# Output projection of the attention layer reorganised: chunks 1 and 2 in one full accumulation, chunks 0 and 3 split, and the window schedule and second-FFN placement adjusted

A Trainium2 kernel in raw Bass for eight cores, reviewed for correctness before it was run.

## The reference

~~~python
import numpy as np
import jax
import jax.numpy as jnp
def _softmax(x, axis=-1):
    return jax.nn.softmax(x, axis=axis)
def _gelu(x):
    return jax.nn.gelu(x, approximate=True)
def _silu(x):
    return jax.nn.silu(x)
def _sigmoid(x):
    return jax.nn.sigmoid(x)
def _layernorm(x, axis=-1, eps=1e-5):
    m = jnp.mean(x, axis=axis, keepdims=True)
    v = jnp.var(x, axis=axis, keepdims=True)
    return (x - m) / jnp.sqrt(v + eps)
def _scatter_add(tgt, idx, src, axis=0):
    return tgt.at[idx].add(src)
def _segment_sum(src, seg, n):
    return jax.ops.segment_sum(src, seg, n)
kernel_name = 'mk_macaron_d1_jaxref_1024_a3c2a1'
def setup_inputs(seed: int = 0):
    np.random.seed(seed)
    _w = jnp.asarray
    def _L0_attn_setup():
        import jax, jax.numpy as jnp
        import numpy as np
        import math
        N_HEADS, D_HEAD, D_MODEL = (16, 64, 1024)
        B, S = (4, 2048)
        NEG_MASK = -100000.0
        key = jax.random.key(seed)
        ks = jax.random.split(key, 9)
        bound = math.sqrt(6.0 / (D_MODEL + D_HEAD))
        def w(k):
            return jax.random.uniform(k, (N_HEADS, D_MODEL, D_HEAD), jnp.float32, -bound, bound)
        return {'x': jax.random.normal(ks[0], (B, S, D_MODEL), jnp.float32), 'Q_w': w(ks[1]), 'Q_b': jnp.zeros((N_HEADS, D_HEAD), jnp.float32), 'K_w': w(ks[2]), 'K_b': jnp.zeros((N_HEADS, D_HEAD), jnp.float32), 'V_w': w(ks[3]), 'V_b': jnp.zeros((N_HEADS, D_HEAD), jnp.float32), 'O_w': jax.random.uniform(ks[4], (N_HEADS, D_HEAD, D_MODEL), jnp.float32, -bound, bound), 'O_b': jnp.zeros((D_MODEL,), jnp.float32)}
    _L0_attn_in = _L0_attn_setup()
    def _L0_ffn_setup():
        import jax, jax.numpy as jnp
        import numpy as np
        D_MODEL, D_FF, RANK = (1024, 4096, 256)
        B, S = (4, 4096)
        key = jax.random.key(seed)
        ks = jax.random.split(key, 7)
        return {'x': jax.random.normal(ks[0], (B, S, D_MODEL), dtype=jnp.float32), 'U1': jax.random.normal(ks[1], (D_MODEL, RANK), dtype=jnp.float32) * 0.02, 'V1': jax.random.normal(ks[2], (RANK, D_FF), dtype=jnp.float32) * 0.02, 'b1': jnp.zeros((D_FF,), dtype=jnp.float32), 'U2': jax.random.normal(ks[3], (D_FF, RANK), dtype=jnp.float32) * 0.02, 'V2': jax.random.normal(ks[4], (RANK, D_MODEL), dtype=jnp.float32) * 0.02, 'b2': jnp.zeros((D_MODEL,), dtype=jnp.float32)}
    _L0_ffn_in = _L0_ffn_setup()
    _d = {
        "L0_attn_x": _L0_attn_in["x"],
        "L0_attn_Q_w": _L0_attn_in["Q_w"],
        "L0_attn_Q_b": _L0_attn_in["Q_b"],
        "L0_attn_K_w": _L0_attn_in["K_w"],
        "L0_attn_K_b": _L0_attn_in["K_b"],
        "L0_attn_V_w": _L0_attn_in["V_w"],
        "L0_attn_V_b": _L0_attn_in["V_b"],
        "L0_attn_O_w": _L0_attn_in["O_w"],
        "L0_attn_O_b": _L0_attn_in["O_b"],
        "L0_ffn_U1": _L0_ffn_in["U1"],
        "L0_ffn_V1": _L0_ffn_in["V1"],
        "L0_ffn_b1": _L0_ffn_in["b1"],
        "L0_ffn_U2": _L0_ffn_in["U2"],
        "L0_ffn_V2": _L0_ffn_in["V2"],
        "L0_ffn_b2": _L0_ffn_in["b2"],
    }
    _x0 = _d["L0_attn_x"]
    _d["L0_attn_x"] = jax.random.normal(jax.random.fold_in(jax.random.key(seed), 1), (8, 2048, 1024), dtype=_x0.dtype)
    del _x0
    return _d
def reference(L0_attn_x, L0_attn_Q_w, L0_attn_Q_b, L0_attn_K_w, L0_attn_K_b, L0_attn_V_w, L0_attn_V_b, L0_attn_O_w, L0_attn_O_b, L0_ffn_U1, L0_ffn_V1, L0_ffn_b1, L0_ffn_U2, L0_ffn_V2, L0_ffn_b2):
    def _L0_attn_ref(x, Q_w, Q_b, K_w, K_b, V_w, V_b, O_w, O_b):
        import jax, jax.numpy as jnp
        import numpy as np
        import math
        N_HEADS, D_HEAD, D_MODEL = (16, 64, 1024)
        B, S = (4, 2048)
        NEG_MASK = -100000.0
        q = jnp.einsum('bpm,hmd->bphd', x, Q_w) + Q_b
        k = jnp.einsum('bpm,hmd->bphd', x, K_w) + K_b
        v = jnp.einsum('bpm,hmd->bphd', x, V_w) + V_b
        logits = jnp.einsum('bqhd,bkhd->bhqk', q, k) / math.sqrt(D_HEAD)
        s = logits.shape[-1]
        causal = jnp.triu(jnp.ones((s, s), dtype=bool), k=1)
        logits = jnp.where(causal, NEG_MASK, logits)
        scores = jax.nn.softmax(logits, axis=-1)
        attn = jnp.einsum('bhqk,bkhd->bqhd', scores, v)
        return jnp.einsum('bqhd,hdm->bqm', attn, O_w) + O_b
    def _L0_ffn_ref(x, U1, V1, b1, U2, V2, b2):
        import jax, jax.numpy as jnp
        import numpy as np
        D_MODEL, D_FF, RANK = (1024, 4096, 256)
        B, S = (4, 4096)
        P = jnp.einsum('bsd,dr->bsr', x, U1)
        H = jax.nn.gelu(jnp.einsum('bsr,rf->bsf', P, V1) + b1)
        Q = jnp.einsum('bsf,fr->bsr', H, U2)
        return jnp.einsum('bsr,rd->bsd', Q, V2) + b2
    x = L0_attn_x
    x = x + 0.5 * _L0_ffn_ref(_layernorm(x, axis=-1), L0_ffn_U1, L0_ffn_V1, L0_ffn_b1, L0_ffn_U2, L0_ffn_V2, L0_ffn_b2)
    x = x + _L0_attn_ref(_layernorm(x, axis=-1), L0_attn_Q_w, L0_attn_Q_b, L0_attn_K_w, L0_attn_K_b, L0_attn_V_w, L0_attn_V_b, L0_attn_O_w, L0_attn_O_b)
    x = x + 0.5 * _L0_ffn_ref(_layernorm(x, axis=-1), L0_ffn_U1, L0_ffn_V1, L0_ffn_b1, L0_ffn_U2, L0_ffn_V2, L0_ffn_b2)
    return x
~~~

## The kernel before

This version passed the check below.

Parts that the change does not touch are left out, as marked.

~~~python
import collections
import itertools
import numpy as np
import ml_dtypes
import concourse.bass as bass
import concourse.mybir as mybir
from concourse.bass_utils import run_bass_kernel_spmd
F32 = mybir.dt.float32
BF16 = mybir.dt.bfloat16
AF = mybir.ActivationFunctionType
OP = mybir.AluOpType
AX = mybir.AxisListType
S = 2048
D = 1024
NM = D // 128
NP = 8
RK = 256
DF = 4096
NF = DF // 128
TC = 512
NCH = S // TC
EPS = 1e-5
KB = 1024
C_B1, C_B2, C_QB, C_KB, C_OB, NCOL = 0, 32, 40, 48, 56, 64
class Queue:
    def __init__(self, nc, name):
        self.sem = nc.alloc_semaphore("q_" + name)
# ... lines 28 to 54 left out
class Landing:
    def __init__(self, nc, name):
        self.sem = nc.alloc_semaphore("d_" + name)
# ... lines 58 to 62 left out
def build_nc(debug=()):
    nc = bass.Bass("TRN2", target_bir_lowering=False, dynamic_dma_scratch_size=2048)
    def dram(name, shape, dt=F32, kind="ExternalInput"):
        return nc.dram_tensor(name, shape, dt, kind=kind).ap()
# ... lines 67 to 87 left out
    PE, ACT, DVE, POOL, SP = (Queue(nc, n) for n in ("pe", "act", "dve", "pool", "sp"))
    pos = [2176]
    def region(size):
        o = pos[0]
        pos[0] += size
        assert pos[0] <= 229344, pos[0]
        return o
    def at(name, shape, dt, off):
        return nc.alloc_sbuf_tensor_at(name, [128] + shape, dt, offset=off)
    R_X, R_YB, R_AT = region(64 * KB), region(32 * KB), region(32 * KB)
    R_V, R_QK, R_PT, R_W = region(24 * KB), region(24 * KB), region(8 * KB), region(16 * KB)
    R_SQ, R_RS, R_VAR = region(8 * KB), region(4 * KB), region(4 * KB)
    R_C = region(5 * KB)
    x = at("x", [NCH, NM, TC], F32, R_X)
    yb = at("yb", [NCH, NM, TC], BF16, R_YB)
    attn = at("attn", [NCH, NP, TC], BF16, R_AT)
    sq = at("sq", [NM, TC], BF16, R_SQ)
    rstd = at("rstd", [2, TC], F32, R_RS)
# ... lines 106 to 127 left out
    ps = nc.alloc_psum_tensor("ps", [128, 8, 512], F32)
    bank_free = {b: None for b in range(8)}
    ld_cb, ld_cf, ld_of, ld_cols, ld_vb = (Landing(nc, n) for n in ("cb", "cf", "of", "cols", "vb"))
    t_cb = ld_cb.load(SP, cbf[:, :, :], d_cb)
    ld_x = [[Landing(nc, f"x{c}{i}") for i in range(4)] for c in range(NCH)]
    t_x = [[None] * 4 for _ in range(NCH)]
    def load_x(c, i):
        t_x[c][i] = ld_x[c][i].load(SP, x[:, c, 2 * i:2 * i + 2, :], d_x[c, :, 2 * i:2 * i + 2, :])
# ... lines 136 to 139 left out
    def ln_square(q, i, src, ready, free, buf):
        o, a = buf[:, 2 * i:2 * i + 2, :], src[:, 2 * i:2 * i + 2, :]
        q.need(ready, free)
        if q is ACT:
            return q.do(lambda e: e.activation(o, a, AF.Square))
        return q.do(lambda e: e.tensor_tensor(o, a, a, OP.mult))
# ... lines 146 to 193 left out
    def ffn_v1(F, g):
# ... lines 195 to 198 left out
        PE.run(lambda e: e.matmul(ps[:, b, :], F["v1"][:, fc // 4, 0, 128 * (fc % 4):128 * (fc % 4 + 1)],
                                  F["pb"][:, c % 2, 0, :], start=True, stop=False))
        t = PE.do(lambda e: e.matmul(ps[:, b, :], F["v1"][:, fc // 4, 1, 128 * (fc % 4):128 * (fc % 4 + 1)],
                                     F["pb"][:, c % 2, 1, :], start=False, stop=True))
        if fc == NF - 1:
            F["pb_free"][c % 2] = t
# ... lines 205 to 228 left out
    def ffn_v2(F, c, m, b):
        PE.need(F["t_qm"][c], F["t_v2"], bank_free[b])
        PE.run(lambda e: e.matmul(ps[:, b, :], F["v2"][:, 0, 128 * m:128 * (m + 1)], F["qm"][:, c % 2, 0, :],
                                  start=True, stop=False))
        t = PE.do(lambda e: e.matmul(ps[:, b, :], F["v2"][:, 1, 128 * m:128 * (m + 1)], F["qm"][:, c % 2, 1, :],
                                     start=False, stop=True))
        if m == NM - 1:
            F["qm_free"][c % 2] = t
# ... lines 237 to 241 left out
    def new_ffn(**kw):
        F = dict(t_pb={}, t_gelu={}, t_u2={}, t_qm={}, pb_free=[None, None], qm_free=[None, None],
# ... lines 244 to 250 left out
    NST = 6
# ... lines 252 to 262 left out
    st_n = [0]
    def stage(src):
        i = st_n[0] % NST
        st_n[0] += 1
        SP.need(st_free[i])
        return i, ld_st[i].load(SP, stg[:, i, :], src)
    u1_st = [stage(d_u1[i].rearrange("p c r -> p (c r)")) for i in range(2)]
    for i in range(4):
        load_x(0, i)
# ... lines 272 to 275 left out
    def load_v1u2(j):
        w_in["v1", j] = stage(d_v1[j].rearrange("p a f -> p (a f)"))
        w_in["u2", j] = stage(d_u2[j].rearrange("p c r -> p (c r)"))
    def cast_v1u2(j):
        i, t = w_in["v1", j]
# ... lines 281 to 287 left out
    def load_v2():
        for r in range(2):
            w_in["v2", r] = stage(d_v2[r])
    def center_v2():
        F1["t_v2"], F1["t_v2r"] = [], []
# ... lines 293 to 307 left out
    def center_b2():
        DVE.need(t_b2h)
        t = DVE.do(lambda e: e.tensor_reduce(small[:, 37:38], b2h, AX.X, OP.add))
        PE.need(t, t_of, bank_free[6])
        t = PE.do(lambda e: e.matmul(ps[:, 6, 0:1], onef[:, :], small[:, 37:38], start=True, stop=True))
        DVE.need(t)
        t = DVE.do(lambda e: e.tensor_copy(mb2, ps[:, 6, 0:1]))
# ... lines 315 to 366 left out
    t_mu = {}
    ld_mu = [Landing(nc, f"mu{i}") for i in range(NCH)]
    def keep_mean(c, b, tok):
        DVE.need(tok, st_free[5] if c >= 2 else None)
        t_mu[c] = DVE.do(lambda e: e.tensor_copy(mu[c], ps[:, b, :]))
        bank_free[b] = [bank_free[b], t_mu[c]]
    L = {"sqf": sq_free, ("c", 0): cast0}
# ... lines 374 to 383 left out
    t_b2h = DVE.do(lambda e: e.tensor_scalar(b2h, cols[:, C_B2:C_B2 + 8], 0.5, None, OP.mult))
    t_yb = [None] * NCH
    sq1 = at("sq1", [NM, TC], BF16, R_W + 8 * KB)
    def ln1_prep(c, i):
# ... lines 388 to 400 left out
    def mean_out(c, b):
        PE.need(F1["t_qm"][c], F1["t_v2"], bank_free[b])
        PE.run(lambda e: e.matmul(ps[:, b, :], rmb[:, 0, :], qm[:, c % 2, 0, :], start=True, stop=False))
        t = PE.do(lambda e: e.matmul(ps[:, b, :], rmb[:, 1, :], qm[:, c % 2, 1, :], start=False, stop=True))
        F1["qm_free"][c % 2] = t
        DVE.need(t, F1["t_b2"], [F1["t_xin"][c, m] for m in range(NM)])
# ... lines 407 to 411 left out
    def ln2_tile(c, m, b):
        t = ffn_v2(F1, c, m, b)
        if m % 2:
            def square():
                L.setdefault(("s2", c), []).append(ln_square(ACT, m // 2, x[:, c], t, L["sqf"], sq))
            if c == NCH - 1:
                soon(1500, square)
            else:
# ... lines 420 to 432 left out
    def f1_break(c, banks):
        lo = 0 if c + 1 < NCH else 1
        hi = 2 if c >= 1 else 1
        t = ln_rstd(lo, hi, [L.get(("v", c + 1)), L.get(("v2", c - 1))])
        if c >= 1:
            L["r2", c - 1] = t
        if c + 1 < NCH:
            tk = u1_chunk(F1, c + 1, banks, yb[:, c + 1], None)
            L["u1", c + 1] = tk
# ... lines 442 to 455 left out
    for i in range(4):
        put(0, 18 + i, load_x, 2, i)
        put(1, 5 + i, load_x, 3, i)
    for i, s in enumerate((18, 20, 23, 26)):
        put(0, s, ln1_prep, 1, i)
    put(0, 28, ln1_stat, 1, 5, 6)
# ... lines 462 to 464 left out
    for m in range(NM):
        put(0, 4 + 3 * m, x_center, 0, m)
        for c in range(1, NCH):
            put(c, (0, 1, 2, 5, 8, 11, 20, 21)[m] if c > 1 else (4, 7, 10, 13, 16, 19, 20, 21)[m], x_center, c, m)
    for c in range(1, NCH):
        for m in range(8):
            put(c, (3 if c > 1 else 5) + (3 * m) // 2, ln2_tile, c - 1, m, (7, 5, 6)[m % 3])
        put(c, 15 if c > 1 else 17, mean_out, c - 1, 6)
        put(c, 17 if c > 1 else 18, ln2_stat, c - 1, 7)
        if c + 1 < NCH:
            for i in range(4):
                put(c, 14 + i, ln1_prep, c + 1, i)
# ... lines 477 to 480 left out
    def stream(F, chunks, head=()):
        n = chunks * NF
        for g in range(n + 2):
# ... lines 484 to 487 left out
            if g >= 2:
# ... lines 489 to 491 left out
                if u % NF:
                    ffn_u2(F, u)
        assert not extra, extra.keys()
    ld_sc = [Landing(nc, f"sc{i}") for i in range(4)]
    t_sc = []
# ... lines 497 to 501 left out
    V = [at(f"V{i}", [16, 2, 192], BF16, R_V + 12 * KB * i) for i in range(2)]
    QZ = [at(f"QZ{i}", [2, S], BF16, R_QK + 12 * KB * i) for i in range(2)]
    KM = [at(f"KM{i}", [S], BF16, R_QK + 12 * KB * i + 8 * KB) for i in range(2)]
# ... lines 505 to 510 left out
    LR = [at("LR0", [TC], F32, R_RS + 2 * KB), at("LR1", [TC], F32, R_VAR + 2 * KB)]
# ... lines 512 to 529 left out
    def run_due(upto=None):
        t = now[0] if upto is None else upto
        for a in [a for a in agenda if a[0] <= t]:
            agenda.remove(a)
            a[1]()
    def main_bank():
        ab_n[0] += 1
        return 6 + ab_n[0] % 2
    def side_bank():
        return 6 + (ab_n[0] + 1) % 2
    def w_load(i, src, free=None):
# ... lines 541 to 546 left out
    def qk_proj(p, which, ch, q=DVE, b=None):
        s = (p + 1) % 2
        b = main_bank() if b is None else b
        PE.need(t_w["qk"[which], p], t_yb[ch], bank_free[b])
        t = None
        for k in range(NM):
# ... lines 553 to 557 left out
            else:
                t = PE.do(f)
        if ch == NCH - 1:
            wq_free[which] = t
        if p == 0:
# ... lines 563 to 568 left out
        q.need(t, qk_free[s], t_cols)
        if p == 0 and which == 1:
            q.need(L["mud", 0 if ch < 2 else 1])
        toks = []
        if which == 0:
            for h in range(2):
                r = slice(64 * h, 64 * h + 64)
                toks.append(DVE.do(lambda e, r=r, h=h: e.tensor_scalar(
                    QZ[s][r, h, csl], ps[r, b, :], cols[r, C_QB + p:C_QB + p + 1], None, OP.add)))
        elif q is ACT:
            toks.append(ACT.do(lambda e: e.activation(
                KM[s][:, csl], ps[:, b, :], AF.Identity, bias=cols[:, C_KB + p:C_KB + p + 1])))
# ... lines 581 to 586 left out
        def squares():
            DVE.need(toks, nfree[n] if p or nfree[n] else st_free[3])
            if which == 0:
                for h in range(2):
# ... lines 591 to 601 left out
    def norm(p, which, ch, b=None):
        n, tn = L["n", p, which, ch]
        nsq, nfree = (nsq_b, nsqb_free) if p == 0 else (nsq_a, nsq_free)
        b = side_bank() if b is None else b
        PE.need(tn, bank_free[b])
        t = PE.do(lambda e: e.matmul(ps[:, b, :], blk2, nsq[:, n, :], start=True, stop=True))
        nfree[n] = t
        DVE.need(t)
# ... lines 610 to 628 left out
    def bound_out(p):
        b = side_bank()
        PE.need(L["u", p], bank_free[b], t_cf)
        for h in range(2):
            f = lambda e, h=h: e.matmul(ps[:, b, h:h + 1], sel[:, h, :], ucol[:, 3:4], start=True, stop=True)
            if h == 0:
                PE.run(f)
# ... lines 636 to 662 left out
    def bound0_out(cs):
        b, n = side_bank(), len(cs)
        v = uc0[:, cs[0]:cs[-1] + 1]
        PE.need(L["u0", cs[0]], bank_free[b], t_cf)
        for h in range(2):
            f = lambda e, h=h: e.matmul(ps[:, b, n * h:n * h + n], sel[:, h, :], v, start=True, stop=True)
            if h == 0:
                PE.run(f)
# ... lines 671 to 681 left out
    def v_proj(gr, kt0, b=None):
        b = main_bank() if b is None else b
        PE.need(t_w["v", gr], t_yb[kt0 // 4], bank_free[b])
        for kt in (kt0, kt0 + 1):
# ... lines 686 to 708 left out
    def norm_mid(p, main, which):
        u = 0
        for _ in main:
            yield 1
            u += 1
            if u == 4:
                for w, ch in which:
                    yield from norm(p, w, ch)
    def go(gen):
        for _ in gen:
            pass
# ... lines 720 to 734 left out
    def v_ones(i, k=None):
        POOL.need(st_free, L.get(("v1f", i)))
        v = V[i] if k is None else V[i][:, 4 * k:4 * k + 4]
        t_one.append(POOL.do(lambda e: e.memset(v[:, :, :, 64:128], 1.0)))
    def q_zeros(i):
# ... lines 740 to 774 left out
    put(2, 22, first_stage)
    put(2, 18, lambda: go(qk_proj(0, 0, 0, b=5)))
    put(2, 25, lambda: go(qk_proj(0, 1, 0, b=7)))
    put(2, 27, lambda: go(norm(0, 0, 0, 5)))
    put(2, 28, lambda: go(norm(0, 1, 0, 6)))
    put(2, 29, lambda: go(v_proj(0, 0, 7)))
    put(2, 31, lambda: go(v_proj(0, 2, 5)))
    put(3, 16, lambda: go(qk_proj(0, 0, 1, b=5)))
    put(3, 19, lambda: go(qk_proj(0, 1, 1, b=6)))
    put(3, 21, lambda: go(norm(0, 0, 1, 7)))
    put(3, 23, lambda: go(v_proj(0, 4, 5)))
    put(3, 24, lambda: go(norm(0, 1, 1, 6)))
    put(3, 27, bound0, (0, 1))
    put(3, 31, bound0_root, (0, 1))
    vslot_free = [t_one, t_one]
    stream(F1, NCH)
    POOL.need(F1["t_u2"][127], F1["t_gelu"][127])
    q_zeros(0)
    for b in range(3):
        bank_free[b] = [F1["t_gelu"][g] for g in range(125, 128) if g % 3 == b]
    def bridge():
        yield from v_proj(0, 6)
        for m in range(NM):
            if m == 1:
                yield from bound0_out((0, 1))
            ln2_tile(3, m, main_bank())
            yield 1
            yield 1
        mean_out(3, main_bank())
        L["v1f", 1] = [F1["qm_free"][1], L["mud", 2], L["mud", 3]]
        qk_free[0] = [t_z[2:], F1["qm_free"][1]]
        yield 1
        yield 1
        yield from qk_proj(0, 0, 2)
        if len(L["s2", 3]) < 4:
            run_due(1e12)
        b = main_bank()
        L["sqf"] = t = ln_sum(b, sq, L["s2", 3])
        def root():
# ... lines 814 to 821 left out
        soon(400, root)
        yield from qk_proj(0, 1, 2, ACT)
        yield from norm_mid(0, v_proj(0, 8), [(0, 2)])
        yield from norm_mid(0, v_proj(0, 10), [(1, 2)])
        bound0((2,))
        soon(1500, lambda: bound0_root((2,)))
        while t_yb[3] is None:
            run_due(agenda[0][0])
        yield from qk_proj(0, 0, 3)
        wqk_cast(1, 0)
        if ("u0", 2) not in L:
            run_due(1e12)
        yield from bound0_out((2,))
        yield from qk_proj(0, 1, 3, ACT)
        wqk_cast(1, 1)
        yield from norm_mid(0, v_proj(0, 12), [(0, 3)])
        yield from norm_mid(0, v_proj(0, 14), [(1, 3)])
        bound0((3,))
        soon(1500, lambda: bound0_root((3,)))
# ... lines 841 to 844 left out
    ORDER = [(0, 0), (1, 0), (0, 1), (1, 1), (2, 0), (2, 1), (3, 0), (3, 1)]
    ORDER7 = [(0, 0), (0, 1), (1, 0), (1, 1), (2, 0), (2, 1), (3, 0), (3, 1)]
    steps = []
    for p in range(NP):
        for it, (c, h) in enumerate(ORDER7 if p == NP - 1 else ORDER):
            n = 2 * c + 2
            for r in range(n):
# ... lines 852 to 856 left out
    LAG = 3
    def tile_cols(c, kt):
        return max(0, 128 * (kt - 4 * c))
    def qk_step(i):
# ... lines 861 to 870 left out
        for j in range(2):
            kt = 2 * r + j
            f = lambda e, j=j, kt=kt: e.matmul(
                ps[:, 2 * sl + j, lo:TC], KM[s][:, 128 * kt:128 * (kt + 1)],
                QZ[s][:, h, TC * c + lo:TC * (c + 1)], start=True, stop=True)
            if j == 0:
                PE.run(f)
# ... lines 878 to 889 left out
        if r >= n - 2:
# ... lines 891 to 893 left out
            L["pt", i] = POOL.do(lambda e, v=v: e.tensor_tensor(v, v, mask, OP.mult))
        if r == n - 1 and (i + 1 == len(steps) or steps[i + 1][0] != p):
            L["qkend", p] = t_e[i]
            qk_free[s] = t
    def av_step(i):
# ... lines 899 to 905 left out
        for j in range(2):
            kt = 2 * r + j
            lo = tile_cols(c, kt)
            f = lambda e, kt=kt, lo=lo, j=j: e.matmul(
                ps[:, b, lo:TC], V[gr % 2][:, kt, pr, 64 * h:64 * h + 128], pt[:, i % 4, j, lo:TC],
                start=(kt == 0), stop=(kt == 4 * c + 3), skip_group_check=True)
            if j == 0:
                PE.run(f)
# ... lines 914 to 921 left out
        ACT.need(t, LR_free[q])
        t_ln = ACT.do(lambda e: e.activation(LR[q][vr, :], ps[dr, b, :], AF.Ln))
        tn = []
        def invert():
            ACT.need(t_ln)
            tn.append(ACT.do(lambda e: e.activation(LR[q][vr, :], LR[q][vr, :], AF.Exp, scale=-1.0)))
        def multiply():
            DVE.need(tn, t_sc)
            td = DVE.do(lambda e: e.tensor_tensor(attn[vr, c, p, :], ps[vr, b, :], LR[q][vr, :], OP.mult))
            bank_free[b] = td
            LR_free[q] = td
            t_at[p, c, h] = td
        if i + 1 < len(steps) and steps[i + 1][4] == 2:
            invert()
            later.setdefault(i + LAG + 1, []).append(multiply)
        else:
            later.setdefault(i + LAG + 1, []).append(invert)
            later.setdefault(i + LAG + 2, []).append(multiply)
        if i + 1 == len(steps) or steps[i + 1][0] != p:
            if p % 2:
                vslot_free[gr % 2] = [t]
    def bound0_last():
        if ("u0", 3) not in L:
            run_due(1e12)
        yield from bound0_out((3,))
    def window(p):
        gr = p // 2 + 1
        new = p % 2 == 0 and gr < 4
        more = p + 2 < NP
        mains = [(lambda w=w, ch=ch: qk_proj(p + 1, w, ch)) for w in range(2) for ch in range(4)]
        if gr < 4:
            mains += [(lambda kt=kt: v_proj(gr, kt)) for kt in range(8 * (p % 2), 8 * (p % 2) + 8, 2)]
        if p == NP - 2:
            mains += [(lambda: o_most(*o_left.popleft())) for _ in range(3)]
        after = {}
        if new:
            def new_v():
                vb_load(gr)
                for j in range(2):
                    wv_load(gr, j)
            after[-1] = new_v
            after[3] = lambda: [wv_cast(gr, j) for j in range(2)]
        if more:
            after[4] = lambda: wqk_load(p + 2, 0)
            after[6] = lambda: wqk_cast(p + 2, 0)
            after[8] = lambda: wqk_load(p + 2, 1)
            after[10] = lambda: wqk_cast(p + 2, 1)
        if p == 0:
            yield from bridge()
        if -1 in after:
            after[-1]()
        pend, square_at, bank_at, root_at = list(range(8)), {}, 0.0, None
        def one_norm(n):
            nonlocal root_at, bank_at
            if ("n", p + 1, n // 4, n % 4) not in L:
                run_due(1e12)
            yield from norm(p + 1, n // 4, n % 4)
            bank_at = now[0] + 1300
            if n == 7:
                bound(p + 1)
                root_at = now[0] + 2700
        def small(n, u):
            nonlocal root_at
            if pend and now[0] >= max(bank_at, square_at.get(pend[0], 1e12)) and (u <= 5 or n >= 9):
                yield from one_norm(pend.pop(0))
            elif root_at is not None and ("u", p + 1) not in L and now[0] >= root_at:
                bound_root(p + 1)
                root_at += 1700
            elif root_at is not None and ("u", p + 1) in L and now[0] >= max(root_at, bank_at) and u <= 5:
                root_at = None
                yield from bound_out(p + 1)
        for n, mk in enumerate(mains):
            u = 0
            for _ in mk():
                yield 1
                u += 1
                if p == 0 and n == 0 and u == 7:
                    yield from bound0_last()
                elif u < 8:
                    yield from small(n, u)
            bank_at = now[0] + (2300 if n < 4 else 1500)
            if n < 8:
                square_at[n] = now[0] + (3800 if n < 4 else 2900)
            if n in after:
                after[n]()
        while pend:
            yield from one_norm(pend.pop(0))
        if ("b", p + 1) in L and ("u", p + 1) not in L:
            bound_root(p + 1)
        if p + 1 not in t_nb:
            yield from bound_out(p + 1)
        if gr < 4 and p % 2:
            L["vbuse", gr] = t_V[gr, 15]
    wo = at("wo", [NM, NP, 128], BF16, R_W)
    wos = at("wos", [3, NP, 128], F32, R_V)
    xb3 = [at("xb3a", [NM, TC], BF16, R_QK + 12 * KB), at("xb3b", [NM, TC], BF16, R_V)]
    u1c = at("u1c", [NM, RK], BF16, R_QK + 20 * KB)
    pb2 = at("pb2", [2, 2, TC], BF16, R_V + 8 * KB)
    v1c = at("v1c", [8, 2, 512], BF16, R_YB)
    u2c = at("u2c", [NF, RK], BF16, R_YB + 16 * KB)
    v2c = at("v2c", [2, D], BF16, R_V + 12 * KB)
    qm2 = at("qm2", [2, 2, TC], BF16, R_V + 16 * KB)
    hb2 = at("hb2", [4, TC], BF16, R_PT)
    ld_wo = [Landing(nc, f"wo{i}") for i in range(3)]
    F2 = new_ffn(b2=b2h, t_b2=t_b2h, u1=u1c, v1=v1c, u2=u2c, v2=v2c, hb=hb2, pb=pb2, qm=qm2)
    t_wo = [None] * NM
    t_x2 = [[None] * NM for _ in range(NCH)]
    wos_free = [None] * 3
    WO = (2, 3, 4, 5, 6, 7, 0, 1)
    def wo_load(n):
        SP.need(wos_free[n % 3], vslot_free[0])
        L["wo", n] = ld_wo[n % 3].load(SP, wos[:, n % 3], d_wo[WO[n]])
    def wo_cast(n):
        m = WO[n]
        DVE.need(L["wo", n], wv_free[0], w_stage_free, wq_free[m] if m < 2 else None)
        wos_free[n % 3] = t_wo[m] = DVE.do(lambda e: e.tensor_copy(wo[:, m], wos[:, n % 3]))
        if n + 3 < NM:
            wo_load(n + 3)
    def o_most(c, m):
        b = main_bank()
        PE.need(t_wo[m], bank_free[b])
        t = None
        for k in range(NP - 1):
            PE.need([t_at[k, c, h] for h in range(2)])
            f = lambda e, k=k: e.matmul(ps[:, b, :], wo[:, m, k, :], attn[:, c, k, :], start=(k == 0), stop=(k == NP - 2))
            if k < NP - 2:
                PE.run(f)
                yield 1
            else:
                t = PE.do(f)
        DVE.need(t, t_cols)
        bank_free[b] = DVE.do(lambda e: e.scalar_tensor_tensor(
            x[:, c, m, :], ps[:, b, :], cols[:, C_OB + m:C_OB + m + 1], x[:, c, m, :], OP.add, OP.add))
        yield 1
    def o_last(c, m, b=None):
        b = main_bank() if b is None else b
        PE.need(t_wo[m], bank_free[b], [t_at[NP - 1, c, h] for h in range(2)])
        t = PE.do(lambda e: e.matmul(ps[:, b, :], wo[:, m, NP - 1, :], attn[:, c, NP - 1, :], start=True, stop=True))
        DVE.need(t)
        t = DVE.do(lambda e: e.tensor_tensor(x[:, c, m, :], ps[:, b, :], x[:, c, m, :], OP.add))
        bank_free[b] = t
        t_x2[c][m] = t
        yield 1
    def ln3_cast(c, i):
        if ("c3", c) not in L:
            L["c3", c], L["s3", c] = [None] * 4, [None] * 4
        t = ln_cast(c, i, xb3[c % 2], t_x2[c][2 * i:2 * i + 2], L.get(("xb3f", c % 2)))
        L["c3", c][i] = t
        L["s3", c][i] = ln_square(POOL, i, xb3[c % 2], t, [nsq_free, L.get("sq3f")], sq)
    ln3_prep = ln3_cast
    def ffn2_weights():
        SP.need(L["ybend"], t_sc)
        F2["t_v1"] = [ld_sc[0].load(SP, v1c[:, :, :, :], s_v1)] * 8
        F2["t_u2w"] = [ld_sc[1].load(SP, u2c[:, :, :], s_u2)] * 8
        SP.need(L["qk6"])
        F2["t_u1"] = ld_sc[2].load(SP, u1c[:, :, :], s_u1)
    o_left = collections.deque((c, m) for c in range(NCH) for m in WO)
    O_GATE = (9, 17, 29)
    def window7():
        last = collections.deque((c, n) for c in range(NCH - 1) for n in range(NM))
        stage, since, k1 = 0, 0, {}
        while o_left or last or stage < 6:
            moved = False
            if last and rounds[0] >= O_GATE[last[0][0]] and (last[0][0] == 0 or stage >= 3):
                c, n = last.popleft()
                assert (c, WO[n]) not in o_left
                yield from o_last(c, WO[n])
                if n % 2 and c < 2:
                    ln3_cast(c, WO[n] // 2)
                if (c, n) == (0, NM - 1):
                    stage, since = 1, 0
                moved = True
            if stage == 1 and since >= 3:
                b1 = main_bank()
                k1["t1"] = ln_sum(b1, xb3[0], L["c3", 0])
                for m in range(NM):
                    yield 1
                k1["t1"] = ln_var1(0, b1, k1["t1"], None)
                stage, since, moved = 2, 0, True
            elif stage == 2 and since >= 2:
                b2 = main_bank()
                t2 = ln_sum(b2, sq, L["s3", 0])
                L["sq3f"] = t2
                for m in range(NM):
                    yield 1
                k1["v"] = ln_var2(0, b2, t2, k1["t1"])
                stage, since, moved = 3, 0, True
            elif stage == 3 and since >= 1:
                L["r3", 0] = ln_rstd(0, 1, k1["v"])
                F2["pb_free"][0] = wos_free
                L["xb3f", 0] = []
                stage, since = 4, 0
            elif stage in (4, 5) and since >= 2:
                b, m = main_bank(), stage - 4
                t = u1_half(F2, 0, m, b, xb3[0], None)
                for _ in range(NM):
                    yield 1
                u1_evict_half(F2, 0, m, b, t, L["r3", 0])
                L["xb3f", 0].append(t)
                stage, since, moved = stage + 1, 1, True
            if o_left and (len(o_left) > 2 or rounds[0] >= 40):
                yield from o_most(*o_left.popleft())
                since += 1
                moved = True
            if not moved:
                if rounds[0] >= 40:
                    since += 1
                else:
                    yield 0
    hooks = {(6, 4): lambda: [wo_load(n) for n in range(3)]}
    for n, k in enumerate(((6, 11), (6, 14), (6, 18), (6, 22), (6, 26), (6, 30), (7, 0), (7, 2))):
        hooks[k] = lambda n=n: wo_cast(n)
    hooks[7, 14] = ffn2_weights
    rounds = [0]
    win, acc, want, share = None, 0, 0, {}
    def spread(p, first, last, units):
        spare = []
        for k in range(first, last):
            i = 40 * p + k
            r, n = steps[i][3:5]
            act = 580 if r == n - 1 else 1020
            pe = 218 if r == n - 1 else 431
            for d, t in ((0, 600), (1, 620)):
                j = i - LAG - d
                if j >= 0 and steps[j][3] == steps[j][4] - 1:
                    act += t
            if i >= LAG:
                r, n = steps[i - LAG][3:5]
                pe += 218 if r == n - 1 else 380 if r == n - 2 else 431
            spare.append(act - pe)
        lo, hi = -2000.0, 8000.0
        for _ in range(60):
            mid = (lo + hi) / 2
            lo, hi = (mid, hi) if sum(max(0.0, mid + v) for v in spare) < 216.0 * units else (lo, mid)
        f = [max(0.0, hi + v) / 216.0 for v in spare]
        f = [0.5 * f[j] + 0.25 * (f[max(j - 1, 0)] + f[min(j + 1, len(f) - 1)]) for j in range(len(f))]
        return dict(zip(range(first, last), itertools.accumulate(f)))
    def pull(upto):
        nonlocal acc
        while acc < upto:
            got = next(win, None)
            if not got:
                return
            acc += got
            now[0] += 216 * got
            run_due()
    for i in range(len(steps) + LAG + 3):
        if i < len(steps):
            p, c, h, r, n, it = steps[i]
            k = i - 40 * p
            if k == 0:
                if win is not None:
                    pull(10 ** 6)
                if p == NP - 1:
                    L["ybend"] = wq_free
                    L["qk6"] = qk_free[1]
                    L["xb3f", 0] = qk_free[1]
                    L["xb3f", 1] = wos_free
                win = window(p) if p < NP - 1 else window7()
                acc = 0
                if p == 0:
                    share = {k: 13 + 4 * k if k < 4 else 25 + 6.5 * (k - 3) for k in range(12)}
                    share.update({k: 77 + v for k, v in spread(p, 12, 38, 19 + 96 + 9).items()})
                elif p < NP - 2:
                    share = spread(p, 0, 38, 96 + 9)
                elif p == NP - 2:
                    share = spread(p, 0, 40, 64 + 9 + 21)
                else:
                    share = spread(p, 0, 40, 7 * len(o_left) - 14 + 24 + 32)
            rounds[0] = k if p == NP - 1 else 0
            if (p, k) in hooks:
                hooks[p, k]()
            while p == 0 and c not in t_nb0:
                pull(acc + 1)
            qk_step(i)
            want = share.get(k, 0)
        elif i == len(steps):
            rounds[0] = 40
            for b in range(4):
                bank_free[b] = t_e[len(steps) - 1 - (1 if (len(steps) - 1) % 2 != b // 2 else 0)]
        for fn in later.pop(i, []):
            fn()
        tight = False
        if LAG <= i < len(steps) + LAG:
            j = i - LAG
            tight = steps[j][3] == 0 and j > 0 and steps[j - 1][4] == 2 and i < len(steps)
        if tight:
            pull(want)
        if LAG <= i < len(steps) + LAG:
            av_step(i - LAG)
        if i < len(steps) and not tight:
            pull(want)
        elif len(steps) <= i < len(steps) + LAG:
            pull(acc + 7)
    ACT.do(lambda e: e.activation(small[:, 25:26], epsc, AF.Gelu_apprx_tanh))
    go(win)
    for n, b in enumerate((6, 7, 4, 3, 5)):
        go(o_last(3, WO[n], b))
    F2["t_v2"] = None
    SP.need(t_av[len(steps) - 1], t_at[7, 3, 1])
    F2["t_v2"] = ld_sc[3].load(SP, v2c[:, :, :], s_v2)
    F2["qm_free"] = [[t_av[len(steps) - 1]], [t_av[len(steps) - 1]]]
    for g in range(-4, 0):
        F2["t_u2"][g] = t_av[len(steps) - 1]
    F2["pb_free"][1] = wos_free
    ld_out = Landing(nc, "out")
    mu2 = at("mu2", [2, TC], F32, R_V + 20 * KB)
    ld_mu2 = [Landing(nc, f"mu2{i}") for i in range(2)]
    t_mu2 = {}
    def mean_load(c):
        SP.need(L["mud", c], t_av[len(steps) - 1], [F2["t_xin"][c - 2, m] for m in range(NM)] if c >= 2 else None)
        t_mu2[c] = ld_mu2[c % 2].load(SP, mu2[:, c % 2, :], s_mu[c:c + 1, :].partition_broadcast(128))
    def mean_in(c, m):
        DVE.need(t_mu2[c], L["c3", c][m // 2], t_x2[c][m])
        F2["t_xin"][c, m] = DVE.do(lambda e: e.tensor_tensor(
            x[:, c, m, :], x[:, c, m, :], mu2[:, c % 2, :], OP.add))
    def out_tile(c, m, b):
        t = ffn_v2(F2, c, m, b)
        SP.need(t)
        ld_out.load(SP, d_out[c, :, m, :], x[:, c, m, :])
    def f2_stat(c, b1, b2):
        a = ln_sum(b1, xb3[c % 2], L["c3", c])
        b = ln_sum(b2, sq, L["s3", c])
        L["sq3f"] = b
        L["v3", c] = ln_var(0, b1, a, b2, b, F2["rstd0_free"])
    def f2_break(c):
        t = ln_rstd(0, 1, L["v3", c + 1])
        tk = u1_chunk(F2, c + 1, (6, 7), xb3[(c + 1) % 2], None)
        L["xb3f", (c + 1) % 2] = tk
        u1_evict(F2, c + 1, (6, 7), tk, t)
    extra = {}
    for n, b in ((5, 5), (6, 6), (7, 7)):
        put(0, n - 4, lambda n=n, b=b: go(o_last(3, WO[n], b)))
    for c in range(NCH):
        if c >= 1:
            for m in range(8):
                put(c, 4 + m, out_tile, c - 1, m, (7, 5, 6)[m % 3])
        if c + 1 < NCH:
            if c >= 1:
                for i in range(4):
                    put(c, 8 + 2 * i, ln3_prep, c + 1, i)
            put(c, 18, f2_stat, c + 1, 5, 6)
            put(c, 21, f2_break, c)
        put(c, 0, mean_load, c)
        for m in range(8):
            put(c, 22 + m, mean_in, c, m)
    stream(F2, NCH)
    for m in range(NM):
        out_tile(3, m, (5, 6, 7)[m % 3])
    SP.need((ld_out.sem, ld_out.n))
    with nc.Block() as blk:
        blk.sync(SP.play)
        blk.tensor(PE.play)
        blk.scalar(ACT.play)
        blk.vector(DVE.play)
        blk.gpsimd(POOL.play)
    return nc
def host_inputs(inputs):
    f = lambda n: np.asarray(inputs["L0_" + n])
    x = f("attn_x")
    def proj(w):
        w = w.transpose(1, 0, 2).reshape(NM, 128, NP, 128)
        return np.ascontiguousarray(w.transpose(2, 1, 0, 3))
    cols = np.zeros((128, NCOL), np.float32)
    for off, v in ((C_B1, f("ffn_b1")), (C_B2, f("ffn_b2")), (C_QB, f("attn_Q_b")), (C_KB, f("attn_K_b")),
                   (C_OB, f("attn_O_b"))):
        v = v.reshape(-1, 128).T
        cols[:, off:off + v.shape[1]] = v
    cbf = np.zeros((128, 4, 128), np.float32)
    cbf[:, 0] = 1.0 / D
    cbf[0:64, 1, 0:64] = 1.0
    cbf[64:128, 1, 64:128] = 1.0
    cbf[:, 2] = cbf[:, 3] = np.triu(np.ones((128, 128), np.float32))
    cf = np.zeros((128, 2, 128), np.float32)
    cf[0, 0, :] = -0.125
    cf[64, 1, :] = -0.125
    c = np.ascontiguousarray
    common = dict(
        u1=c(f("ffn_U1").reshape(2, 4, 128, RK).transpose(0, 2, 1, 3)),
# ... lines 1301 to 1303 left out
        wq=proj(f("attn_Q_w")), wk=proj(f("attn_K_w")), wv=proj(f("attn_V_w")),
        wo=c(f("attn_O_w").reshape(NP, 128, NM, 128).transpose(2, 1, 0, 3)),
        cols=cols, vb=c(f("attn_V_b").reshape(1, D)),
        cbf=cbf.astype(ml_dtypes.bfloat16), cf=cf, of=np.full((128, 128), 1.0 / D, np.float32))
    return [dict(common, x=c(x[b].reshape(NCH, TC, NM, 128).transpose(0, 3, 2, 1))) for b in range(8)]
def kernel(**inputs):
    in_maps = host_inputs(inputs)
    nc = build_nc()
    res = run_bass_kernel_spmd(nc, in_maps, core_ids=list(range(8)))
    out = np.empty((8, S, D), np.float32)
    for b in range(8):
        out[b] = res.results[b]["out"].transpose(0, 3, 2, 1).reshape(S, D)
    return out
~~~

## The change

The output projection used to run in two passes for every token chunk: seven head pairs first, then the eighth added separately. Chunks 1 and 2 now wait until their last head pair is ready and accumulate all eight pairs in PSUM, which saves sixteen vector adds. Chunk 0 keeps the split so that its layer norm can start early, with its last-pair tiles slipped between the matmuls of other tiles on the side bank. Chunk 3 keeps the split too, and its last-pair tiles and some output tiles move into free places of the second FFN's stream.

~~~diff
--- before.py
+++ after.py
@@ -951,9 +951,9 @@
         mains = [(lambda w=w, ch=ch: qk_proj(p + 1, w, ch)) for w in range(2) for ch in range(4)]
         if gr < 4:
             mains += [(lambda kt=kt: v_proj(gr, kt)) for kt in range(8 * (p % 2), 8 * (p % 2) + 8, 2)]
         if p == NP - 2:
-            mains += [(lambda: o_most(*o_left.popleft())) for _ in range(3)]
+            mains += [(lambda: o_tile(*o_most.popleft())) for _ in range(3)]
         after = {}
         if new:
             def new_v():
                 vb_load(gr)
@@ -1036,26 +1036,29 @@
         DVE.need(L["wo", n], wv_free[0], w_stage_free, wq_free[m] if m < 2 else None)
         wos_free[n % 3] = t_wo[m] = DVE.do(lambda e: e.tensor_copy(wo[:, m], wos[:, n % 3]))
         if n + 3 < NM:
             wo_load(n + 3)
-    def o_most(c, m):
+    def o_tile(c, m, np=NP - 1):
         b = main_bank()
         PE.need(t_wo[m], bank_free[b])
         t = None
-        for k in range(NP - 1):
+        for k in range(np):
             PE.need([t_at[k, c, h] for h in range(2)])
-            f = lambda e, k=k: e.matmul(ps[:, b, :], wo[:, m, k, :], attn[:, c, k, :], start=(k == 0), stop=(k == NP - 2))
-            if k < NP - 2:
+            f = lambda e, k=k: e.matmul(ps[:, b, :], wo[:, m, k, :], attn[:, c, k, :], start=(k == 0), stop=(k == np - 1))
+            if k < np - 1:
                 PE.run(f)
                 yield 1
             else:
                 t = PE.do(f)
         DVE.need(t, t_cols)
-        bank_free[b] = DVE.do(lambda e: e.scalar_tensor_tensor(
+        t = DVE.do(lambda e: e.scalar_tensor_tensor(
             x[:, c, m, :], ps[:, b, :], cols[:, C_OB + m:C_OB + m + 1], x[:, c, m, :], OP.add, OP.add))
+        bank_free[b] = t
+        if np == NP:
+            t_x2[c][m] = t
         yield 1
     def o_last(c, m, b=None):
-        b = main_bank() if b is None else b
+        b = side_bank() if b is None else b
         PE.need(t_wo[m], bank_free[b], [t_at[NP - 1, c, h] for h in range(2)])
         t = PE.do(lambda e: e.matmul(ps[:, b, :], wo[:, m, NP - 1, :], attn[:, c, NP - 1, :], start=True, stop=True))
         DVE.need(t)
         t = DVE.do(lambda e: e.tensor_tensor(x[:, c, m, :], ps[:, b, :], x[:, c, m, :], OP.add))
@@ -1074,25 +1077,27 @@
         F2["t_v1"] = [ld_sc[0].load(SP, v1c[:, :, :, :], s_v1)] * 8
         F2["t_u2w"] = [ld_sc[1].load(SP, u2c[:, :, :], s_u2)] * 8
         SP.need(L["qk6"])
         F2["t_u1"] = ld_sc[2].load(SP, u1c[:, :, :], s_u1)
-    o_left = collections.deque((c, m) for c in range(NCH) for m in WO)
+    o_most = collections.deque((c, m) for c in (0, NCH - 1) for m in WO)
     O_GATE = (9, 17, 29)
+    O_END = 2
     def window7():
-        last = collections.deque((c, n) for c in range(NCH - 1) for n in range(NM))
+        full = collections.deque((c, m) for c in range(1, NCH - 1) for m in WO)
+        last = collections.deque(WO)
         stage, since, k1 = 0, 0, {}
-        while o_left or last or stage < 6:
+        def last_one():
+            nonlocal stage, since
+            m = last.popleft()
+            assert (0, m) not in o_most
+            yield from o_last(0, m)
+            if m % 2:
+                ln3_cast(0, m // 2)
+            if not last:
+                stage, since = 1, 0
+        while o_most or full or last or stage < 6:
             moved = False
-            if last and rounds[0] >= O_GATE[last[0][0]] and (last[0][0] == 0 or stage >= 3):
-                c, n = last.popleft()
-                assert (c, WO[n]) not in o_left
-                yield from o_last(c, WO[n])
-                if n % 2 and c < 2:
-                    ln3_cast(c, WO[n] // 2)
-                if (c, n) == (0, NM - 1):
-                    stage, since = 1, 0
-                moved = True
-            if stage == 1 and since >= 3:
+            if stage == 1 and since >= 2:
                 b1 = main_bank()
                 k1["t1"] = ln_sum(b1, xb3[0], L["c3", 0])
                 for m in range(NM):
                     yield 1
@@ -1118,11 +1123,27 @@
                     yield 1
                 u1_evict_half(F2, 0, m, b, t, L["r3", 0])
                 L["xb3f", 0].append(t)
                 stage, since, moved = stage + 1, 1, True
-            if o_left and (len(o_left) > 2 or rounds[0] >= 40):
-                yield from o_most(*o_left.popleft())
+            tile = None
+            if full and rounds[0] >= O_GATE[full[0][0]]:
+                c, m = full.popleft()
+                tile = o_tile(c, m, NP)
+            elif o_most and (len(o_most) > O_END or rounds[0] >= 40):
+                c, m = o_most.popleft()
+                tile = o_tile(c, m)
+            if tile is not None:
+                for u, _ in enumerate(tile):
+                    yield 1
+                    if u in (2, 5) and last and rounds[0] >= O_GATE[0] and (0, last[0]) not in o_most:
+                        yield from last_one()
+                if c == 1 and m % 2:
+                    ln3_cast(1, m // 2)
                 since += 1
+                moved = True
+            elif last and rounds[0] >= O_GATE[0] and (0, last[0]) not in o_most:
+                main_bank()
+                yield from last_one()
                 moved = True
             if not moved:
                 if rounds[0] >= 40:
                     since += 1
@@ -1186,9 +1207,9 @@
                     share = spread(p, 0, 38, 96 + 9)
                 elif p == NP - 2:
                     share = spread(p, 0, 40, 64 + 9 + 21)
                 else:
-                    share = spread(p, 0, 40, 7 * len(o_left) - 14 + 24 + 32)
+                    share = spread(p, 0, 40, 7 * (len(o_most) - O_END) + 8 * 16 + 8 + 32)
             rounds[0] = k if p == NP - 1 else 0
             if (p, k) in hooks:
                 hooks[p, k]()
             while p == 0 and c not in t_nb0:
@@ -1211,13 +1232,11 @@
             av_step(i - LAG)
         if i < len(steps) and not tight:
             pull(want)
         elif len(steps) <= i < len(steps) + LAG:
-            pull(acc + 7)
+            pull(acc + 2)
     ACT.do(lambda e: e.activation(small[:, 25:26], epsc, AF.Gelu_apprx_tanh))
     go(win)
-    for n, b in enumerate((6, 7, 4, 3, 5)):
-        go(o_last(3, WO[n], b))
     F2["t_v2"] = None
     SP.need(t_av[len(steps) - 1], t_at[7, 3, 1])
     F2["t_v2"] = ld_sc[3].load(SP, v2c[:, :, :], s_v2)
     F2["qm_free"] = [[t_av[len(steps) - 1]], [t_av[len(steps) - 1]]]
@@ -1249,14 +1268,15 @@
         tk = u1_chunk(F2, c + 1, (6, 7), xb3[(c + 1) % 2], None)
         L["xb3f", (c + 1) % 2] = tk
         u1_evict(F2, c + 1, (6, 7), tk, t)
     extra = {}
-    for n, b in ((5, 5), (6, 6), (7, 7)):
-        put(0, n - 4, lambda n=n, b=b: go(o_last(3, WO[n], b)))
+    for n, (g, b) in enumerate(((3, 5), (4, 6), (5, 7), (6, 5), (22, 5), (22, 6), (23, 7), (23, 5))):
+        put(0, g, lambda n=n, b=b: go(o_last(3, WO[n], b)))
     for c in range(NCH):
         if c >= 1:
             for m in range(8):
-                put(c, 4 + m, out_tile, c - 1, m, (7, 5, 6)[m % 3])
+                put(c, 4 + m if m < 6 else 16 + m if c + 1 < NCH else 4 + m, out_tile, c - 1, m,
+                    (7, 5, 6)[m % 3] if m < 6 or c + 1 == NCH else 5)
         if c + 1 < NCH:
             if c >= 1:
                 for i in range(4):
                     put(c, 8 + 2 * i, ln3_prep, c + 1, i)
~~~

## The check

The check is the build for the chip, then a run in the instruction-level simulator with its race detector on. The run must end, and the outputs must be finite and agree with the reference within bounds. The ways it can end:

A. it passes
B. a data race: two accesses to the same memory (SBUF, PSUM or DRAM) that nothing orders, a PSUM bank conflict among them
C. a semaphore race: a wait that different increments can meet, or an increment or clear that is not ordered with a wait and can change what the wait sees
D. deadlock or hang: instructions wait on each other for ever, whether the build finds the cycle, the simulator stops, or the run times out
E. NaN or inf turns up in an output or on the way
F. wrong values: finite, but they differ from the reference by more than the check allows
G. a read of memory that was never written or still holds another tile's data, or an access out of bounds
H. the build refuses the kernel: no space, an operand or instruction that the hardware rules do not allow, or a check of the builder such as low-precision accumulation
I. the chip stops the program with an error

## The review, before the run

**Buffer `sq` (least trust).** `ln3_cast` writes squares of either chunk into the one buffer `sq`: `ln_square(POOL, i, xb3[c % 2], t, [nsq_free, L.get("sq3f")], sq)`. `xb3` is doubled by `c % 2`, but `sq` is not.

The only reader of chunk 0's squares in the window is stage 2: `t2 = ln_sum(b2, sq, L["s3", 0])`, followed by `L["sq3f"] = t2`. A chunk-1 square issued before stage 2 finds no `"sq3f"` in `L`, so it waits for nothing that PE reads. The old loop prevented this with `(last[0][0] == 0 or stage >= 3)`. The new one starts chunk 1 on `rounds[0] >= O_GATE[full[0][0]]` alone and calls `ln3_cast(1, m // 2)` after each odd `m`.

Whether stage 2 still comes first depends on the trip counts:
- `o_most` holds 16 tiles. Three go in window 6, which leaves 13; `O_END` keeps 2, so 11 tiles of 7 units may run.
- `spread(p, 0, 40, 245)` gives about 62 units by the end of round 8, so nine tiles are done when `O_GATE[0] = 9` opens.
- The two remaining tiles carry four `last_one` calls. The other four go through the `elif`. `last` empties near unit 85, about round 12, and sets `stage, since = 1, 0`.
- No tile is then allowed: `o_most` has 2 left and `full` is closed until round 17. `since` grows only with a tile (or at round 40), so the loop yields 0.
- At round 17, tile (1,2) makes `since` 1. Tile (1,3) then issues `ln3_cast(1, 1)`, and only after it does `since` reach 2 and stage 1 run.
- Stage 2 needs two more tiles, (1,4) and (1,5). The second issues `ln3_cast(1, 2)`, and the next loop pass issues `ln_sum(b2, sq, ...)` with no yield between.

So POOL writes `sq[:, 2:4]` and `sq[:, 4:6]` with chunk-1 squares while PE's read of all of chunk 0's `sq` is still to come. Of POOL, the PE read waits only for `L["s3", 0]`, which are older POOL counts. The POOL write waits for the cast and for `nsq_free`.

An accidental order through the mask products on POOL is ruled out. Those are issued at rounds 16 and 17 before the pull, and the next at round 22, while stage 2 falls near round 19. For `sq[:, 4:6]` nothing at all lies between. Slower or faster pacing does not help, since at most about three tiles remain after round 9. If POOL wins, chunk 0's variance is also wrong, but the unordered pair comes first.

**Side bank in `o_last`.** `side_bank()` is the bank that the open `o_tile` does not hold. Two calls in one tile share it through `bank_free[b]`. The `elif` flips with `main_bank()` first. Safe.

**Accumulation in `o_tile`.** `start=(k == 0)`, `stop=(k == np - 1)`, and the interleaved `start=True` is in the other bank. The Trainium skill's PSUM page limits that clear to the bank written. Safe.

**`t_at` keys.** For pair 7, the multiplies of chunks 0, 1 and 2 are issued at rounds 8, 16 and 28; the gates are 9, 17 and 29. Safe.

**`o_last` before its own `o_tile`.** The chunk-0 tiles finish at 35 units, well before round 9. Safe.

**`t_x2`.** Set by the full tile when `np == NP`, by `o_last` otherwise. Chunk 3 is complete by step 23 of chunk 0, and `ln3_prep(3, i)` runs in chunk 2. Safe.

**`xb3[1]` over `wos`.** `L["xb3f", 1] = wos_free`, and the casts end at hook (7, 2). Safe.

**FFN stream banks.** `o_last` at steps 22 and 23 and `out_tile` on bank 5 follow `f2_stat` and `f2_break` through `bank_free`. The `qm` slot of chunk c-1 is still its own at step 23. Safe as far as the shown lines go.

**Termination.** At round 40 `since` advances without a tile and every deque drains. No wait points forward in program order. Names and closures (`np` as a parameter, `nonlocal`) resolve. Shapes and dtypes are unchanged.

Chances: A 6%, B 80%, C 1%, D 2%, E 1%, F 8%, G 1%, H 1%, I 0%.

Forecast: B

## The result

The version failed with a data race.

~~~text
RaceCondition: Single-core race (core 0)
READ(sq_46) without proper synchronization with prior op WRITE(sq_46) which is Pool instruction #175, but this READ is only synchronized with Pool instructions through #173.
Prior Instruction I-8912 :  PL TensorTensor out=[dt.bfloat16@sq_46_set+1024:[[4096, 128], [1, 1024]]] in=[dt.bfloat16@xb3b_86_set+1024:[[4096, 128], [1, 1024]], dt.bfloat16@xb3b_86_set+1024:[[4096, 128], [1, 1024]]] op=AluOpType.mult  update:S[q_pool]++1
Current Instruction I-4396 :  PE Matmult out=[dt.float32@ps_set+3584:[[4096, 128], [1, 512]]] in=[dt.bfloat16@sq_46_set+1024:[[4096, 128], [1, 512]], dt.bfloat16@cb_49_set:[[512, 128], [1, 128]]] start_tensor_calc=False stop_tensor_calc=False tile_size=(128, 128) tile_position=(0, 0) 
~~~

## The repair

A later version passed the same check. Against the failing version:

~~~diff
--- before.py
+++ after.py
@@ -1078,29 +1078,29 @@
         F2["t_u2w"] = [ld_sc[1].load(SP, u2c[:, :, :], s_u2)] * 8
         SP.need(L["qk6"])
         F2["t_u1"] = ld_sc[2].load(SP, u1c[:, :, :], s_u1)
     o_most = collections.deque((c, m) for c in (0, NCH - 1) for m in WO)
     O_GATE = (9, 17, 29)
     O_END = 2
     def window7():
         full = collections.deque((c, m) for c in range(1, NCH - 1) for m in WO)
         last = collections.deque(WO)
-        stage, since, k1 = 0, 0, {}
+        stage, since, k1, held = 0, 0, {}, collections.deque()
         def last_one():
             nonlocal stage, since
             m = last.popleft()
             assert (0, m) not in o_most
             yield from o_last(0, m)
             if m % 2:
                 ln3_cast(0, m // 2)
             if not last:
                 stage, since = 1, 0
-        while o_most or full or last or stage < 6:
+        while o_most or full or last or held or stage < 6:
             moved = False
             if stage == 1 and since >= 2:
                 b1 = main_bank()
                 k1["t1"] = ln_sum(b1, xb3[0], L["c3", 0])
                 for m in range(NM):
                     yield 1
                 k1["t1"] = ln_var1(0, b1, k1["t1"], None)
                 stage, since, moved = 2, 0, True
             elif stage == 2 and since >= 2:
@@ -1118,32 +1118,34 @@
                 stage, since = 4, 0
             elif stage in (4, 5) and since >= 2:
                 b, m = main_bank(), stage - 4
                 t = u1_half(F2, 0, m, b, xb3[0], None)
                 for _ in range(NM):
                     yield 1
                 u1_evict_half(F2, 0, m, b, t, L["r3", 0])
                 L["xb3f", 0].append(t)
                 stage, since, moved = stage + 1, 1, True
+            while held and stage >= 3:
+                ln3_cast(1, held.popleft())
             tile = None
             if full and rounds[0] >= O_GATE[full[0][0]]:
                 c, m = full.popleft()
                 tile = o_tile(c, m, NP)
             elif o_most and (len(o_most) > O_END or rounds[0] >= 40):
                 c, m = o_most.popleft()
                 tile = o_tile(c, m)
             if tile is not None:
                 for u, _ in enumerate(tile):
                     yield 1
                     if u in (2, 5) and last and rounds[0] >= O_GATE[0] and (0, last[0]) not in o_most:
                         yield from last_one()
                 if c == 1 and m % 2:
-                    ln3_cast(1, m // 2)
+                    held.append(m // 2)
                 since += 1
                 moved = True
             elif last and rounds[0] >= O_GATE[0] and (0, last[0]) not in o_most:
                 main_bank()
                 yield from last_one()
                 moved = True
             if not moved:
                 if rounds[0] >= 40:
                     since += 1
~~~

## Which parts matter

Each of these was run through the same check:

- only the part of the repair at lines 1087 to 1087 (from `stage, since, k1 = 0, 0, {}`) of the failing version: failed with a data race, as before
- the repair without its part at lines 1097 to 1097 (from `while o_most or full or last or stage < 6:`) of the failing version: passed the check
- the repair without its part at lines 1140 to 1140 (from `ln3_cast(1, m // 2)`) of the failing version: failed with a data race, as before

## Why

**The fault.** `sq` is one buffer that serves both chunks' squares, while `xb3` is doubled by `c % 2`. `ln3_cast` gives a write to `sq` only `[nsq_free, L.get("sq3f")]` as its `free` tokens. `L.get` is evaluated while the program is being built, and `L["sq3f"] = t2`, the first setting of that key, comes in stage 2, right after `t2 = ln_sum(b2, sq, L["s3", 0])`. A chunk-1 square that is built before stage 2 therefore gets `None`, and POOL does not wait for PE's read of chunk 0's squares.

The old loop admitted a last-pair tile only on `(last[0][0] == 0 or stage >= 3)`, so chunk 1 was cast after stage 2. The new loop starts chunk 1 on `rounds[0] >= O_GATE[full[0][0]]` alone and runs `ln3_cast(1, m // 2)` after each odd `m`.

**The order of events.** `full` yields m = 2, 3, 4, 5, … for chunk 1. Suppose `last` has emptied with `stage, since = 1, 0`, two tiles of `o_most` are held back by `O_END`, and nothing else may run until round 17.
- Tile (1, 2) makes `since` 1.
- Tile (1, 3) issues `ln3_cast(1, 1)`, then makes `since` 2, and stage 1 runs.
- Tiles (1, 4) and (1, 5) follow, the second issuing `ln3_cast(1, 2)`.
- Only then does stage 2 read `sq`.

If `since` had stood at 1 instead, stage 2 would come one tile earlier, but `ln3_cast(1, 1)` would still precede it.

**The message fits.**
- The write goes to `sq_46_set+1024` with length 1024. A row is 512 elements, so this is rows 2 and 3, or `i = 1`.
- Its input is `xb3b`, an odd chunk.
- The read is of row 2 into `ps_set+3584`, which is bank 7. `f2_stat` puts its sum of `sq` in bank 6, so the reader is stage 2 of `window7`, whose bank is 6 or 7.
- Rows 0 and 1 raised nothing, because chunk 1's `i = 0` comes last in `WO`.
- PE had seen POOL only through #173, and the write is #175.

In code order the overwrite stands before the read it destroys. A wait of PE on that write would order this pair and leave chunk 0's variance built partly from chunk-1 squares (not run).

**The repair.** `held.append(m // 2)` replaces the direct call, and `while held and stage >= 3:` issues the cast later. Stage 2 sets `"sq3f"` before it sets `stage` to 3, so the deferred square picks up the PE token and waits for the read. This is a cure: the write moves behind the read and is ordered against it.

The runs agree. Without the change at line 1140 the race returned. The new `held` variable alone did not remove the race. The added `or held` in the loop condition is not needed here, since the repair passed without it. No run takes just the draining loop out of the repair; without it `window7` would never cast chunk 1, and with `or held` kept its loop would not end (not run).

**Not settled.** The message does not show whether `ln3_cast(1, 2)` also preceded the read, nor what POOL instructions #173 and #174 are. The body of `ln_sum` is left out.

## On a chip

It would very likely do harm: POOL's write does not wait for PE's read of chunk 0's squares and, on the count above, is issued at least one tile before it, so chunk 0's layer norm before the second FFN would take its variance partly from chunk-1 squares. This rests on the code and on the Trainium skill's architecture page, which says that engines run in parallel and that unsynchronised access to the same memory is a real hazard; no chip run is shown.

## The review in hindsight

The review was right in letter and cause. The deciding step was to ask which token guards the single buffer: "A chunk-1 square issued before stage 2 finds no `"sq3f"` in `L`, so it waits for nothing that PE reads." It then set the removed `stage >= 3` condition beside the new gate and counted `since` tile by tile, which showed `ln3_cast(1, 1)` before stage 2. The message names exactly that write, to rows 2 and 3, and a read of row 2.

The phrase "If POOL wins" is true, but it does not say how likely that is. The review's own count puts the write two tiles ahead of the read in program order, so the old squares are lost even if the two accesses are synchronised in that order. That matters for the repair: a wait of PE on the write is not enough; the write has to come after the read or go to another buffer.

## What to carry to other kernels

When a change alters the order in which a builder emits work, look for every guard fetched with a lookup that may still be empty, such as `L.get("sq3f")`. If the write is emitted before the read that sets the token, no wait for that read is emitted. Check each buffer separately: the input here was doubled by chunk and the buffer of squares was not. When a scheduling condition like `stage >= 3` is removed, find which buffer it protected, and check that the write is still emitted after the read and waits on the token that the read sets.
